# A change to a kernel

A Trainium2 kernel in raw Bass. Each change is traced through the code before it is run; then its result is given, and at the end why.

## The kernel

This version passes the check below. Parts that the changes do not touch are left out, as marked.

~~~python
import math
from contextlib import ExitStack
import concourse.bass as bass
import numpy as np
from concourse import mybir
F32 = mybir.dt.float32
F32R = mybir.dt.float32r
I32 = mybir.dt.int32
U32 = mybir.dt.uint32
ALU = mybir.AluOpType
ACT = mybir.ActivationFunctionType
AXX = mybir.AxisListType.X
P = 128
B, S, D = 16, 64, 512
TOK = B * S
NT = TOK // P
KC = D // P
HALF = TOK // 2
NH, HD = 32, 128
# ... lines 20 to 28 left out
OFF = -3.0e38
# ... lines 30 to 32 left out
NRAW = 2
def f32(ap):
    return ap.bitcast(F32)
def build_program(nc, io):
    ctx = ExitStack()
    def sb(stack, name, shape, dt=F32):
        return stack.enter_context(nc.sbuf_tensor("sb_" + name, shape, dt))
    def sem(name):
        return ctx.enter_context(nc.semaphore(name))
    xtok = sb(ctx, "xtok", [P, NT, D])
# ... lines 43 to 48 left out
    bankY = [ctx.enter_context(nc.psum_tensor(f"bankY{i}", [P, 512], F32)) for i in range(2)]
    bankO = ctx.enter_context(nc.psum_tensor("bankO", [P, 2, 512], F32))
    raw_of = {phase: [sem(f"{phase}_raw{i}") for i in range(NRAW)] for phase in "AGCEF"}
    def load_ahead(sp, w_low, blocks, w_raw, sources):
        sp.wait_ge(w_low, blocks)
        for i, (dst, src) in enumerate(sources):
            sp.dma_start(dst, src).then_inc(w_raw[i], 16)
    def group_sources(first):
        return [(raw[i][:], io["w_attn"][first * 10 + i]) for i in range(NRAW)]
    def high_part(dst, src):
        return nc.gpsimd.tensor_tensor(dst, src, zero[0:src.shape[0]].to_broadcast([src.shape[0], src.shape[1]]), ALU.add)
    def product(out, pairs, start=True, stop=True):
        for i, (lhs, rhs) in enumerate(pairs):
            last = nc.tensor.matmul(out, lhs, rhs, start=start and i == 0, stop=stop and i == len(pairs) - 1)
        return last
    def three(lhs, rhs):
        return [(lhs[0], rhs[0]), (lhs[0], rhs[1]), (lhs[1], rhs[0])]
    def window(kt, b, *lead):
        at = S + b * S - (S if b % 2 == 0 else 0)
        return kt[(*lead, slice(at, at + P))]
    ln_stat = sem("ln_stat"); ln_mean = sem("ln_mean"); ln_sqrt = sem("ln_sqrt"); ln_rstd = sem("ln_rstd"); ln_offset = sem("ln_offset")
    ln_norm = sem("ln_norm"); ln_last = sem("ln_last"); ln_tr = sem("ln_tr"); ln_high = sem("ln_high"); ln_low = sem("ln_low"); out_done = sem("out_done")
# ... lines 71 to 75 left out
    ln_banks = [bankT[0], bankT[1], bankA[0], bankA[1], bankY[0], bankY[1], bankT[0], bankT[1]]
    EARLY = range(4)
    def ln_roots(act, n, g):
        first, end = LN_GROUPS[g]
        act.wait_ge(ln_mean, n * NT + end)
        nc.scalar.activation(rstd[:, first:end], moments[:, first:end, 1], ACT.Sqrt, bias=epsilon[:]).then_inc(ln_sqrt, 1)
    def ln_scale(act, n, g):
        act.wait_ge(ln_offset, n * len(LN_GROUPS) + g + 1)
        for t in range(LN_GROUPS[g][0], min(LN_GROUPS[g][1], NT - 1)):
            nc.scalar.activation(xtok[:, t, :], xtok[:, t, :], ACT.Identity, bias=offset[:, t:t + 1], scale=rstd[:, t:t + 1]).then_inc(ln_norm, 1)
# ... lines 86 to 96 left out
    def ln_follow(dve, n, t, early=0):
        nc.vector.bn_stats(stats[:, t, :], xtok[:, t, :]).then_inc(ln_stat, 1)
# ... lines 99 to 107 left out
        if t == NT - 1:
            dve.wait_ge(ln_offset, (n + 1) * len(LN_GROUPS))
            nc.vector.tensor_scalar(xtok[:, t, :], xtok[:, t, :], rstd[:, t:t + 1], offset[:, t:t + 1], ALU.mult, ALU.add).then_inc(ln_last, 1)
    def ln_low_parts(dve, n, tiles=range(NT)):
        for t in tiles:
            dve.wait_ge(ln_high, n * NT + t + 1)
            nc.vector.tensor_tensor(xT[1][:, :, t * P:(t + 1) * P], ln_banks[t][:].rearrange("p (k c) -> p k c", k=KC),
                                    f32(xT[0][:, :, t * P:(t + 1) * P]), ALU.subtract).then_inc(ln_low, 1)
    def ln_high_parts(act, n, tiles=range(NT)):
        for t in tiles:
            act.wait_ge(ln_tr, n * NT + t + 1)
            nc.scalar.activation(xT[0][:, :, t * P:(t + 1) * P],
                                 ln_banks[t][:].rearrange("p (k c) -> p k c", k=KC), ACT.Copy).then_inc(ln_high, 1)
    def ln_tensor(pe, n, tiles=range(4, NT)):
        for t in tiles:
# ... lines 123 to 125 left out
            for k in range(KC):
                done = nc.tensor.transpose(ln_banks[t][:, k * P:(k + 1) * P], xtok[:, t, k * P:(k + 1) * P], ident[:])
            done.then_inc(ln_tr, 1)
    raw_small = [raw[0][:, i * FB:(i + 1) * FB] for i in range(NRAW)]
    def store(sp, n):
        for t in range(NT):
            wait_normalised(sp, n, t)
            sp.dma_start(io["out"][:, t, :], xtok[:, t, :]).then_inc(out_done, 16)
# ... lines 134 to 136 left out
    def softmax_stages(tag):
        return {k: sem(f"{tag}_{k}") for k in ("masked", "max", "sub", "exp", "sum", "inv", "prob")}
    def in_turns(*steps):
        steps = [s for s in steps if s]
        while steps:
            steps = [s for s in steps if next(s, steps) is not steps]
    UNITS = KC * NT
    HEADS = NH // KC
    LAST_CHUNK = UNITS - NT
    AHEAD = 3
# ... lines 147 to 153 stand in the diff
    t_ready = sem("A_tready"); pt_done = sem("A_ptdone"); o_ready = sem("A_oready"); o_done = sem("A_odone")
    e_high = sem("A_ehigh"); e_low = sem("A_elow"); o_high = sem("A_ohigh"); o_low = sem("A_olow")
    y_ready = sem("A_yready"); y_done = sem("A_ydone")
    with ExitStack() as mem:
        with ExitStack() as early:
            table_rows = sb(early, "table_rows", [P, NT, 2 * P])
        wqk = [sb(mem, f"Awqk{i}", [P, 2, KC, P], F32R) for i in range(2)]
        wbig = [sb(mem, f"Awbig{i}", [P, KC, D], F32R) for i in range(2)]
        V = sb(mem, "AV", [P, KC, B, P])
        with ExitStack() as early:
# ... lines 164 to 185 stand in the diff
            if kind == "v":
                return rawv[:, i, :], io["wv"][:, i * D:(i + 1) * D], [w[:, i, :] for w in wbig]
            at = raw[through_raw.index(x) % NRAW]
            if kind == "qk":
                return at[:, 0:D], io["wqk"][i // 2, i % 2], [w[:, i % 2].rearrange("p k n -> p (k n)") for w in wqk]
            if kind == "p":
                return at[:], io["wp"][:, i * BLK:(i + 1) * BLK], [w[:, i * BLK:(i + 1) * BLK] for w in flat(wbig)]
            return at[:], io["ctxT"][:, i, :], [c[:, i, :] for c in cT]
        banks_before = lambda c, i: (NT if c else 0) + 4 * c + i
        v_blocks = lambda rows, j: V[rows].rearrange("p c b (m j d) -> p (c b m) j d", j=2, d=A_HD)[:, :, j, :]
# ... lines 196 to 199 left out
        with nc.Block() as block:
            @block.sync
            def _(sp):
                def load(x):
                    at, src, _ = place(x)
                    if x[0] == "v":
                        sp.dma_start(at, src).then_inc(v_raw[x[1]], 16)
                        return
                    m = through_raw.index(x)
                    if m >= NRAW:
                        sp.wait_ge(w_low, order.index(through_raw[m - NRAW]) + 1)
                    sp.dma_start(at, src).then_inc(w_raw[m % NRAW], 16)
                def features(k):
                    sp.dma_start(rawx[:, k, :], io["xT"][:, k, :]).then_inc(in_xT[k], 16)
                load(("qk", 0))
                features(0)
                load(("qk", 1))
                features(1)
                for dst, name in ((bqk, "bqk"), (own, "own")):
                    sp.dma_start(dst[:], io[name]).then_inc(first, 16)
                features(2)
                features(3)
                for k in range(KC):
# ... lines 223 to 229 stand in the diff
                    load(x)
                load_ahead(sp, w_low, len(order), raw_of["G"], group_sources(0))
            @block.gpsimd
            def _(pool):
# ... lines 234 to 240 stand in the diff
                        pool.wait_ge(v_raw[i], 16)
                    else:
                        m = through_raw.index(x)
# ... lines 244 to 251 stand in the diff
                    if x == ("qk", 1):
                        for z in qz:
                            nc.gpsimd.memset(z[:], 0.0).then_inc(zeroed, 1)
                    if x == ("v", KC - 1):
                        pool.wait_ge(zeroed, 4)
# ... lines 257 to 262 stand in the diff
                    nc.gpsimd.indirect_dma_start(out=table_rows[:, t, :], out_offset=None, in_=io["rope"],
                                                 in_offset=bass.IndirectOffsetOnAxis(ap=row[:, t:t + 1], axis=0)).then_inc(gathered, 16)
            @block.tensor
            def _(pe):
                for k in range(KC):
                    pe.wait_ge(in_low, k + 1)
                    for i in range(4):
                        if k == 0 and i < 2:
                            pe.wait_ge(w_low, order.index(("qk", i)) + 1)
                        done = product(kqbank[i], three([w[:, i % 2, k, :] for w in wqk], [w[:, k, i // 2 * HALF:(i // 2 + 1) * HALF] for w in xT]), start=k == 0, stop=k == KC - 1)
                        if k == KC - 1:
                            done.then_inc(a_ready, 1)
                def values(t):
                    if t >= 2:
                        v_drained(pe, t - 2)
                    for k in range(KC):
                        if t == 0:
                            pe.wait_ge(w_low, order.index(("v", k)) + 1)
                        done = product(bankT[t % 2][:], three([w[:, k, t * P:(t + 1) * P] for w in xT], [w[:, k, :] for w in wbig]), start=k == 0, stop=k == KC - 1)
                    done.then_inc(a_ready, 1)
                def project(c, i, chunks):
                    a, h = i % 2, i // 2
                    if 0 in chunks:
                        if h == 0:
                            pe.wait_ge(w_low, order.index(("qk", 2 * c + a)) + 1)
# ... lines 288 to 292 left out
                    done = product(bankY[a][:], [x for k in chunks for x in three([w[:, a, k, :] for w in wqk], [w[:, k, cols] for w in xT])],
                                   start=0 in chunks, stop=KC - 1 in chunks)
                    if KC - 1 in chunks:
                        done.then_inc(a_ready, 1)
# ... lines 297 to 307 left out
                def attend(n):
# ... lines 309 to 315 left out
                    if n >= LAST_CHUNK + 2:
                        pe.wait_ge(o_low, n - 1 - LAST_CHUNK)
                    elif n >= 2:
                        pe.wait_ge(o_done, n - 1)
                    pe.wait_ge(pt_done, n + 1)
                    for a in range(2):
                        for e in range(2):
                            for jj in range(2):
                                b, m = 2 * bp_ + e, jj + (0 if a == e else 2)
                                at = (2 * a + jj) * P + e * S
                                done = nc.tensor.matmul(bankO[32 * m:32 * m + 32, n % 2, e * S:(e + 1) * S], V[:, c, b, 32 * m:32 * m + 32],
                                                        pt[n % 2][:, at:at + S], start=True, stop=True)
                    done.then_inc(o_ready, 1)
                def output_early(t):
                    if t == 0:
                        pe.wait_ge(w_low, order.index(("p", 1)) + 1)
                    if t < 2:
                        pe.wait_ge((k_moved, q_done)[t], 6 * KC)
# ... lines 334 to 348 stand in the diff
                        pe.wait_ge(pt_done, n - 1)
                    else:
                        v_drained(pe, NT - 2 + n)
                    for i in range(4):
                        done = nc.tensor.transpose(bankT[n % 2][:, i * P:(i + 1) * P], sc[n % 3][:, 2 * i:2 * i + 2, :].rearrange("p j k -> p (j k)"), ident[:])
                    done.then_inc(t_ready, 1)
                    if n + AHEAD < UNITS:
                        scores(n + AHEAD)
                    if n < LAST_CHUNK:
                        project(n // NT + 1, n % NT // 2, (range(0, 2), range(2, 4))[n % 2])
                    else:
                        output_early(n - LAST_CHUNK)
                        if n > LAST_CHUNK:
                            output_last(n - LAST_CHUNK - 1)
# ... lines 363 to 366 left out
            def _(act):
                for k in range(KC):
                    act.wait_ge(in_xT[k], 16)
                    nc.scalar.activation(xT[0][:, k, :], rawx[:, k, :], ACT.Copy).then_inc(in_high, 1)
                def values(t):
                    act.wait_ge(a_ready, 4 + t + 1)
                    for e in range(2):
                        for j, rows in enumerate((LOW, HIGH)):
                            nc.scalar.activation(V[rows, :, 2 * t + e, :].rearrange("p c (m j d) -> p c m j d", j=2, d=A_HD)[:, :, :, j, :],
                                                 bankT[t % 2][e * S:(e + 1) * S].rearrange("p (c m j d) -> p c m j d", c=KC, j=2, d=A_HD)[:, :, :, j, :],
                                                 ACT.Copy).then_inc(v_late, 1)
                def keys(c, h):
                    act.wait_ge(a_ready, banks_before(c, 2 * h) + 1)
                    if c or h:
                        act.wait_ge(k_done, 4 * (2 * c + h))
                    src = kqbank[0 if c else 2 * h].rearrange("p (r e s) -> p r e s", e=2, s=S)
# ... lines 383 to 388 stand in the diff
                    for j in range(4):
                        nc.scalar.activation(kd[h][:, :, j, :], kt[:].rearrange("p r e s -> p (r e) s"), ACT.Copy, scale=own[:, j:j + 1]).then_inc(k_done, 1)
                def queries(c, h):
                    act.wait_ge(a_ready, banks_before(c, 2 * h + 1) + 1)
                    if c:
                        act.wait_ge(s_ready, NT * (c - 1) + KC * (h + 1))
                    src = kqbank[1 if c else 2 * h + 1].rearrange("p (r e s) -> p r e s", e=2, s=S)
                    nc.scalar.activation(qz[h][LOW, :, 0:4:3, :], src[LOW], ACT.Identity, bias=bqk[LOW, 0, c:c + 1]).then_inc(q_done, 1)
                    for e in range(2):
                        nc.scalar.activation(qz[h][HIGH, :, 2 - e, :], src[HIGH, :, e, :], ACT.Identity, bias=bqk[HIGH, 0, c:c + 1]).then_inc(q_done, 1)
                def exp(n):
                    act.wait_ge(st["sub"], n + 1)
                    tile = sc[n % 3][:].rearrange("p j k -> p (j k)")
                    nc.scalar.activation(tile, tile, ACT.Exp).then_inc(st["exp"], 1)
                def move(n):
                    c, t = n // NT, n % NT
                    act.wait_ge(o_ready, n + 1)
                    src = bankO[:, n % 2, 0:P]
# ... lines 407 to 427 stand in the diff
                for t in range(5, NT):
                    values(t)
                for n in range(UNITS):
                    act.wait_ge(t_ready, n + 1)
                    if n >= 2:
                        act.wait_ge(o_ready, n - 1)
                    nc.scalar.activation(pt[n % 2][:], bankT[n % 2][:], ACT.Copy).then_inc(pt_done, 1)
                    if n:
# ... lines 436 to 448 stand in the diff
            def _(dve):
                nc.vector.memset(v_blocks(LOW, 1), 0.0).then_inc(v_zero, 1)
                for k in range(KC):
                    dve.wait_ge(in_high, k + 1)
                    nc.vector.tensor_tensor(xT[1][:, k, :], rawx[:, k, :], f32(xT[0][:, k, :]), ALU.subtract).then_inc(in_low, 1)
                def values(t):
                    dve.wait_ge(a_ready, 4 + t + 1)
                    for e in range(2):
                        for j, rows in enumerate((LOW, HIGH)):
                            nc.vector.tensor_copy(V[rows, :, 2 * t + e, :].rearrange("p c (m j d) -> p c m j d", j=2, d=A_HD)[:, :, :, j, :],
                                                  bankT[t % 2][e * S:(e + 1) * S].rearrange("p (c m j d) -> p c m j d", c=KC, j=2, d=A_HD)[:, :, :, j, :]).then_inc(v_early, 1)
                def front(n):
                    s3 = sc[n % 3][:]
# ... lines 462 to 467 stand in the diff
                    nc.vector.tensor_reduce(mx[:, n % 2, :], s3, AXX, ALU.max).then_inc(st["max"], 1)
                    yield
                    dve.wait_ge(st["max"], n + 1)
                    nc.vector.tensor_tensor(s3, s3, mx[:, n % 2, :].unsqueeze(2).to_broadcast([P, HEADS, S]), ALU.subtract).then_inc(st["sub"], 1)
                def back(n):
                    s3 = sc[n % 3][:]
                    dve.wait_ge(st["exp"], n + 1)
                    nc.vector.tensor_reduce(sm[:, n % 2, :], s3, AXX, ALU.add).then_inc(st["sum"], 1)
                    yield
                    dve.wait_ge(st["sum"], n + 1)
                    nc.vector.reciprocal(ri[:, n % 2, :], sm[:, n % 2, :]).then_inc(st["inv"], 1)
                    yield
                    dve.wait_ge(st["inv"], n + 1)
# ... lines 481 to 514 stand in the diff
                        residual(n - LAST_CHUNK - 1)
                low_last(NT - 1)
                residual(NT - 2)
                residual(NT - 1)
    SLOTS = 2 * NT
    KEYS_AT = SLOTS - 3
    VALUES_AT = {10: 4, 12: 5, 14: 6, 15: 7}
    def slot_banks(u, final):
        banks = []
        if u + 2 < SLOTS or not final:
            banks.append(("S", u + 2))
        if u in VALUES_AT and not final:
            banks.append(("V", VALUES_AT[u]))
# ... lines 528 to 534 left out
    START = [("V", n) for n in range(4)] + [("K", n) for n in range(4)] + [("Q", n) for n in range(4)] + [("Q", 4), ("S", 0), ("S", 1), ("Q", 5)]
    TURN = [x for u in range(SLOTS) for x in slot_banks(u, False)]
    LAST = [x for u in range(SLOTS) for x in slot_banks(u, True)]
    only_qk = lambda order: [x for x in order if x[0] in "QK"]
# ... lines 539 to 543 left out
    class Part:
        def __init__(self, it, order, blocks):
            started = order is not START
            self.it, self.order, self.blocks, self.final = it, order, blocks, order is LAST
# ... lines 548 to 550 left out
        def bank(self, x):
            return self.banks + (self.order.index(x) if x in self.order else -1)
        def qk(self, x):
            return self.qks + (only_qk(self.order).index(x) if x in self.order else -1)
        def buffer(self, x):
            return (self.order.index(x) if x in self.order else -1) % 2
        def swap(self, x):
            return (only_qk(self.order).index(x) if x in self.order else -1) % 2
        def block(self, name):
            return self.weights + self.blocks.index(name) + 1
# ... lines 561 to 563 left out
    group_names = ("w_high", "w_low", "padded", "a_ready", "swapped", "roped", "turned", "qk_done", "v_done",
                   "t_ready", "pt_done", "o_ready", "o_high", "o_low", "wo_used", "y_ready", "y_done")
    group_sems = [raw_of["G"], softmax_stages("G")] + [sem("G_" + name) for name in group_names]
    tabled = sem("G_tabled"); flipped = sem("G_flipped"); bounded = sem("G_bounded"); in_bound = sem("G_inbound")
    def grouped_attention(tag, norm, first, source, rope, following):
        w_raw, st, w_high, w_low, padded, a_ready, swapped, roped, turned, qk_done, v_done, \
            t_ready, pt_done, o_ready, o_high, o_low, wo_used, y_ready, y_done = group_sems
        final = first + NPAIR - 1
        with ExitStack() as mem:
# ... lines 573 to 581 left out
            V = sb(mem, f"{tag}V", [P, NT, 2 * HD])
            sc = [sb(mem, f"{tag}sc{i}", [P, 2, 2, S]) for i in range(4)]
# ... lines 584 to 595 left out
            dst = {"k": [w[:].rearrange("p h k n -> p (h k n)") for w in wk], "v": [w[:].rearrange("p k n -> p (k n)") for w in wv]}
            for i, (q, o) in enumerate(zip(halves(wq, "p h k n -> p (h k n)"), halves(wo, "p h n -> p (h n)"))):
                dst[f"q{i}"] = dst[f"q{i + 2}"] = q
                dst[f"o{i}"] = dst[f"o{i + 2}"] = o
# ... lines 600 to 616 left out
            with nc.Block() as block:
                @block.sync
                def _(sp):
                    if rope:
                        sp.dma_start(mask[:], io["mask"]).then_inc(in_bound, 16)
                    else:
                        sp.dma_start(bound[:], io["causal"]).then_inc(in_bound, 16)
                    def load(part):
                        for n in range(len(part.blocks)):
                            at = part.weights + n
                            if part.order is START and n < NRAW:
                                continue
                            sp.wait_ge(w_low, at - 1)
                            src = io["w_attn"][at] if part.order is not TURN else io["w_attn"][bass.ds(at, 1)].rearrange("a p c -> p (a c)")
                            sp.dma_start(raw[n % 2][:], src).then_inc(w_raw[n % 2], 16)
# ... lines 632 to 634 left out
                def _(pool):
                    part = Part(first, START, START_BLOCKS)
                    for n, name in enumerate(START_BLOCKS):
                        pool.wait_ge(w_raw[n % 2], (part.weights + n - n % 2) * 8 + 16)
                        high_part(dst[name][0], raw[n % 2][:]).then_inc(w_high, 1)
                        pool.wait_ge(w_high, part.weights + n + 1)
                        nc.gpsimd.tensor_tensor(dst[name][1], raw[n % 2][:], f32(dst[name][0]), ALU.subtract).then_inc(w_low, 1)
# ... lines 642 to 644 left out
                def _(pe):
# ... lines 646 to 655 left out
                    def wait_drained(part, x):
                        kind, n = x
# ... lines 658 to 661 left out
                        else:
                            pe.wait_ge(roped if rope else qk_done, part.qk(x) + 1)
                    def take(part, x):
                        at = part.order.index(x)
                        if at >= 2:
                            wait_drained(part, part.order[at - 2])
                        elif part.order is not START:
                            wait_drained(part, ("Q", 5) if at else ("S", 1))
                            if at == 0:
                                wait_drained(part, ("V", 3))
                        return bankA[part.buffer(x)]
                    def project(part, x):
                        bank, (kind, n) = take(part, x), x
                        if part.order is START and not (rope and kind in "KV"):
                            tiles = {"V": max(2 * n + 2, 4), "K": NT // 2 * (n % 2 + 1), "Q": NT // 2 * (n // 4 + 1), "S": NT // 2}[kind]
# ... lines 677 to 695 left out
                        else:
                            t, j = n % NT, n // NT % 2
                            if n % 4 == 0:
                                needed = ("K", 7) if n == SLOTS else ("Q", n // NT * 8 + (3 if t == 0 else 7))
                                pe.wait_ge(qk_done, part.qk(needed) + 1)
                            for hp in range(2):
                                for b in range(2):
                                    at = (hp * 2 + b) * P
                                    done = nc.tensor.matmul(bank[:, at:at + P], qT[:, 2 * t + b, 2 * hp:2 * hp + 2, :].rearrange("p h q -> p (h q)"),
                                                            window(kt, 2 * t + b, slice(None), j), start=True, stop=True)
                        done.then_inc(a_ready, 1)
                    def output(part, u):
# ... lines 708 to 712 left out
                        if u % NT == NT - 1:
                            product(bankY[u % 2][:], pairs[:len(pairs) // 2], stop=False).then_inc(wo_used, 1)
                            product(bankY[u % 2][:], pairs[len(pairs) // 2:], start=False).then_inc(y_ready, 1)
                        else:
                            product(bankY[u % 2][:], pairs).then_inc(y_ready, 1)
# ... lines 718 to 729 left out
                    def start(part):
                        if rope:
                            pe.wait_ge(gathered, 16 * NT)
# ... lines 733 to 766 left out
                def half_of(x):
                    kind, n = x
# ... lines 769 to 773 left out
                def _(act):
# ... lines 775 to 777 left out
                    def queries_or_keys(part, x):
                        act.wait_ge(a_ready, part.bank(x) + 1)
                        if rope:
                            if part.order is not START or only_qk(START).index(x) >= 2:
                                act.wait_ge(qk_done, part.qk(x) - 1)
                            for i in range(2):
                                nc.scalar.activation(sw[part.swap(x)][64 * i:64 * i + 64, :], bankA[part.buffer(x)][64 - 64 * i:P - 64 * i, :], ACT.Copy).then_inc(swapped, 1)
                        else:
                            nc.scalar.activation(half_of(x)[0], bankA[part.buffer(x)][:].rearrange("p (b s) -> p b s", s=S), ACT.Copy).then_inc(qk_done, 1)
                    def values(part, n):
                        act.wait_ge(a_ready, part.bank(("V", n)) + 1)
                        i = n % 4 * 2
                        nc.scalar.activation(V[:, i:i + 2, :].rearrange("p t n -> p (t n)"), bankA[part.buffer(("V", n))][:], ACT.Copy).then_inc(v_done, 1)
# ... lines 791 to 794 left out
                    def weights_high(part, name):
                        if name not in part.blocks:
                            return
                        n = part.blocks.index(name)
                        if name in ("o0", "o2"):
                            act.wait_ge(wo_used, part.it * 2 + (1 if name == "o0" else 2))
                        elif name in ("o1", "o3"):
                            act.wait_ge(y_done, part.it * SLOTS + (2 if name == "o1" else NT + 2))
                        else:
                            used = {"q0": ("Q", 5), "q1": ("Q", 7), "k": ("Q", 5), "v": ("Q", 5), "q2": ("Q", 13), "q3": ("Q", 15)}[name]
                            act.wait_ge(a_ready, part.bank(used) + 1)
                        act.wait_ge(w_raw[n % 2], (part.weights + n - n % 2) * 8 + 16)
                        nc.scalar.activation(dst[name][0], raw[n % 2][:], ACT.Copy).then_inc(w_high, 1)
# ... lines 808 to 817 left out
                    def turn(part):
                        for u in range(SLOTS):
# ... lines 820 to 826 left out
                            nc.scalar.activation(pt[u % 2][:], bankT[u % 2][:, 0:GROUP * S], ACT.Copy).then_inc(pt_done, 1)
# ... lines 828 to 838 left out
                            if len(units) == 1:
                                nc.scalar.activation(of_unit(0, u), unit_bank(u), ACT.Copy).then_inc(o_high, 1)
                            elif units:
                                nc.scalar.activation(of_pair(0), pair_bank, ACT.Copy).then_inc(o_high, 2)
# ... lines 843 to 854 left out
                def _(dve):
# ... lines 856 to 860 left out
                    if rope:
                        def to_table(*tiles):
                            for t in tiles:
                                dve.wait_ge(flipped, t + 1)
                                nc.vector.tensor_copy(table[:, :, t * P:(t + 1) * P], bankO[:, t % 2, 0:2 * P].rearrange("p (a c) -> p a c", a=2)).then_inc(tabled, 1)
# ... lines 866 to 871 left out
                        nc.vector.tensor_tensor(bound[:], bound[:], hidden[:], ALU.add).then_inc(bounded, 1)
# ... lines 873 to 875 left out
                    def rotate(part, *banks):
                        for x in banks:
                            to, h = half_of(x)
                            half, b = slice(h * HALF, (h + 1) * HALF), sw[part.swap(x)]
                            dve.wait_ge(swapped, part.qk(x) * 2 + 2)
# ... lines 881 to 884 left out
                            dve.wait_ge(roped, part.qk(x) + 1)
                            dve.wait_ge(turned, part.qk(x) + 1)
                            nc.vector.tensor_tensor(to, to, b[:].rearrange("p (b s) -> p b s", s=S), ALU.add).then_inc(qk_done, 1)
                            yield
                    def front(part, u):
                        s3 = sc[u % 4][:].rearrange("p a b k -> p a (b k)")
                        s4 = sc[u % 4][:].rearrange("p a b k -> p (a b) k")
                        dve.wait_ge(a_ready, part.bank(("S", u)) + 1)
                        nc.vector.tensor_tensor(s3, bankA[part.buffer(("S", u))][:].rearrange("p (a c) -> p a c", a=2)[:, :, S:S + P],
                                                bound_of(u).unsqueeze(1).to_broadcast([P, 2, P]), ALU.min).then_inc(st["masked"], 1)
# ... lines 895 to 899 left out
                        nc.vector.tensor_tensor(s4, s4, mx[:, u % 2, :].unsqueeze(2).to_broadcast([P, 4, S]), ALU.subtract).then_inc(st["sub"], 1)
                    def back(part, u):
                        s4 = sc[u % 4][:].rearrange("p a b k -> p (a b) k")
                        dve.wait_ge(st["exp"], part.unit(u) + 1)
                        nc.vector.tensor_reduce(sm[:, u % 2, :], s4, AXX, ALU.add).then_inc(st["sum"], 1)
# ... lines 905 to 909 left out
                        nc.vector.tensor_tensor(s4, s4, ri[:, u % 2, :].unsqueeze(2).to_broadcast([P, 4, S]), ALU.mult).then_inc(st["prob"], 1)
                    def residual(part, u):
                        t = u % NT
                        dve.wait_ge(y_ready, part.unit(u) + 1)
                        nc.vector.tensor_tensor(xtok[:, t, :], xtok[:, t, :], bankY[u % 2][:], ALU.add).then_inc(y_done, 1)
# ... lines 915 to 917 left out
                    def weights_low(part, name):
                        if name not in part.blocks:
                            return
                        n = part.blocks.index(name)
                        dve.wait_ge(w_high, part.weights + n + 1)
                        nc.vector.tensor_tensor(dst[name][1], raw[n % 2][:], f32(dst[name][0]), ALU.subtract).then_inc(w_low, 1)
# ... lines 924 to 930 left out
                    def turn(part):
                        for u in range(SLOTS):
# ... lines 933 to 942 left out
                            if units:
                                dve.wait_ge(o_high, part.unit(u) + 1)
                            if len(units) == 1:
                                nc.vector.tensor_tensor(of_unit(1, u), unit_bank(u), f32(of_unit(0, u)), ALU.subtract).then_inc(o_low, 1)
# ... lines 947 to 967 left out
    def split_block(pool, n, rows, cols, dst, raw, w_raw, w_high, w_low):
        src = raw[n % NRAW][0:rows, 0:cols]
# ... lines 970 to 973 left out
    w_raw = raw_of["C"]; w_high = sem("C_whigh"); w_low = sem("C_wlow")
    small = sem("C_small"); a_ready = sem("C_aready"); a_done = sem("C_adone"); route = sem("C_route"); route_exp = sem("C_rexp")
    t_ready = sem("C_tready"); m_high = sem("C_mhigh"); m_low = sem("C_mlow"); y_ready = sem("C_yready"); y_done = sem("C_ydone")
    ER = EXPERTS * RANK
    with ExitStack() as mem:
# ... lines 979 to 991 left out
        with nc.Block() as block:
            @block.sync
            def _(sp):
# ... lines 995 to 998 left out
            def _(pool):
# ... lines 1000 to 1002 left out
            def _(pe):
# ... lines 1004 to 1038 left out
            def _(act):
# ... lines 1040 to 1051 left out
            def add(dve, t):
# ... lines 1053 to 1057 left out
            def _(dve):
# ... lines 1059 to 1094 left out
    w_raw = raw_of["E"]; w_high = sem("E_whigh"); w_low = sem("E_wlow")
    small = sem("E_small"); a_ready = sem("E_aready"); q_done = sem("E_qdone"); s_ready = sem("E_sready"); st = softmax_stages("E")
    t_ready = sem("E_tready"); p_high = sem("E_phigh"); p_low = sem("E_plow"); y_ready = sem("E_yready"); y_done = sem("E_ydone")
    with ExitStack() as mem:
        w2 = [[sb(mem, f"Ew{a}{i}", [P, KC, KC, P], F32R) for i in range(2)] for a in range(2)]
        ft = [sb(mem, f"Eft{i}", [P, NT, D], F32R) for i in range(2)]
        qk = [sb(mem, f"Eqk{a}", [P, KC, TOK]) for a in range(2)]
        bias = sb(mem, "Ebias", [P, 2, KC]); same = sb(mem, "Esame", [P, P])
        sc = [sb(mem, f"Esc{i}", [P, 2, P]) for i in range(4)]
# ... lines 1104 to 1111 left out
        with nc.Block() as block:
            @block.sync
            def _(sp):
# ... lines 1115 to 1119 left out
            def _(pool):
# ... lines 1121 to 1123 left out
            def _(pe):
# ... lines 1125 to 1183 left out
            def _(act):
# ... lines 1185 to 1215 left out
            def _(dve):
# ... lines 1217 to 1257 left out
    w_raw = raw_of["F"]; w_high = sem("F_whigh"); w_low = sem("F_wlow")
    small = sem("F_small"); lr_ready = sem("F_lrready"); lr_high = sem("F_lrhigh"); lr_low = sem("F_lrlow")
    gu_ready = sem("F_guready"); scaled = sem("F_scaled"); g_sum = sem("F_gsum"); u_sum = sem("F_usum"); act_done = sem("F_act")
    d_moved = sem("F_dmoved"); d_sum = sem("F_dsum"); h_done = sem("F_h"); h_high = sem("F_hhigh"); h_low = sem("F_hlow"); d_ready = sem("F_dready")
    y_ready = sem("F_yready"); y_scaled = sem("F_yscaled"); y_sum = sem("F_ysum"); y_done = sem("F_ydone")
    NU = NI * 2
    with ExitStack() as mem:
# ... lines 1265 to 1290 left out
        with nc.Block() as block:
            @block.sync
            def _(sp):
# ... lines 1294 to 1298 left out
            def _(pool):
                for n, (_, rows, cols, kind, dst, i) in enumerate(blocks):
                    src = raw_small[n % 2][0:rows, 0:cols]
# ... lines 1302 to 1323 left out
            def _(pe):
# ... lines 1325 to 1367 left out
            def _(act):
# ... lines 1369 to 1401 left out
            def _(dve):
# ... lines 1403 to 1442 left out
def layouts(i):
# ... lines 1444 to 1461 left out
    bias = np.where(rel[None] <= 0, slopes[:, None, None] * rel[None].astype(np.float32), np.float32(OFF)).astype(np.float32)
# ... lines 1463 to 1516 left out
def kernel(**inputs):
# ... lines 1518 to 1521 left out
    io = {k: nc.dram_tensor("in_" + k, v.shape, mybir.dt.from_np(v.dtype), kind="ExternalInput").ap() for k, v in arrays.items()}
    io["out"] = nc.dram_tensor("out_dram", (P, NT, D), F32, kind="ExternalOutput").ap()
# ... lines 1524 to 1526 left out
~~~

## The check

Each version is built for the chip and then run in the instruction-level simulator with its race detector on. The run must end, and the outputs must be finite and agree with the reference within bounds. A version can fail by a data race, a semaphore race, a deadlock, NaN or inf, wrong values, a read of memory that it has not written, or a refusal by the build. The simulator fills memory that was never written with NaN and refuses most reads of bytes that still belong to an earlier tile.

## Change 1, to the kernel above

~~~diff
--- before.py
+++ after.py
@@ -147,7 +147,7 @@
     v_raw = [sem(f"A_vraw{k}") for k in range(KC)]; w_raw = raw_of["A"]
     w_high = sem("A_whigh"); w_low = sem("A_wlow"); zeroed = sem("A_zeroed"); v_zero = sem("A_vzero")
     in_xT = [sem(f"A_inxT{k}") for k in range(KC)]; in_high = sem("A_inhigh"); in_low = sem("A_inlow"); in_tok = sem("A_intok")
-    clamped = sem("A_clamped"); gathered = sem("A_gathered"); small = sem("A_small"); pbias = sem("A_pbias")
+    clamped = sem("A_clamped"); gathered = sem("A_gathered"); small = sem("A_small"); pbias = sem("A_pbias"); pones = sem("A_pones")
     a_ready = sem("A_aready"); v_early = sem("A_vearly"); v_late = sem("A_vlate"); first = sem("A_first")
     k_moved = sem("A_kmoved"); k_done = sem("A_kdone"); q_done = sem("A_qdone")
     s_ready = sem("A_sready"); st = softmax_stages("A")
@@ -164,22 +164,24 @@
             rawx = sb(early, "rawx", [P, KC, TOK])
             rawv = sb(early, "rawv", [P, KC, D])
         kd = [sb(mem, f"Akd{h}", [P, NT, 4, S]) for h in range(2)]
-        oS = [[sb(mem, f"AoS{i}{p}", [P, KC, P], F32R) for p in range(2)] for i in range(2)]
+        oS = [[sb(mem, f"AoS{i}{p}", [P, KC, P], F32R) for p in range(2)] for i in range(3)]
         qz = [sb(mem, f"Aqz{h}", [P, KC, 4, S]) for h in range(2)]
         kt = sb(mem, "Akt", [P, KC, 2, S])
         first_o = sb(mem, "AfirstO", [P, NT, P])
         alibi = sb(mem, "Aalibi", [P, KC, D])
-        bqk = sb(mem, "Abqk", [P, 2, KC]); bv = sb(mem, "Abv", [P, KC]); bp = sb(mem, "Abp", [P, D])
+        bqk = sb(mem, "Abqk", [P, 2, KC]); bv = sb(mem, "Abv", [P, KC]); ones = sb(mem, "Aones", [96, P], F32R); bp = sb(mem, "Abp", [96, D], F32R)
         pos = sb(mem, "Apos", [P, NT], I32); row = sb(mem, "Arow", [P, NT], U32)
         own = sb(mem, "Aown", [P, 4])
         sc = [sb(mem, f"Asc{i}", [P, HEADS, S]) for i in range(3)]
+        bpr = sc[2][:].rearrange("p j k -> p (j k)")
         pt = [sb(mem, f"Apt{i}", [P, D]) for i in range(2)]
         mx = sb(mem, "Amx", [P, 2, HEADS]); sm = sb(mem, "Asm", [P, 2, HEADS]); ri = sb(mem, "Ari", [P, 2, HEADS])
         kqbank = [bankY[0][:], bankY[1][:], bankO[:, 0, :], bankO[:, 1, :]]
         LOW, HIGH = slice(0, S), slice(S, P)
         flat = lambda ws: [w[:].rearrange("p k n -> p (k n)") for w in ws]
         order = [("qk", 0), ("qk", 1)] + [("v", k) for k in range(KC)] + [("c", 0), ("c", 1), ("qk", 2), ("qk", 3), ("c", 2), ("p", 0), ("p", 1)]
-        order += [("qk", i) for i in range(4, 2 * KC)] + [("c", 3)]
+        order += [("qk", 4), ("qk", 5), ("c", 3), ("qk", 6), ("qk", 7)]
+        IN_LOOP = {1: ("p", 0), 4: ("p", 1), 5: ("qk", 4), 8: ("qk", 5), 9: ("c", 3), 13: ("qk", 6), 16: ("qk", 7)}
         through_raw = [x for x in order if x[0] != "v"]
         def place(x):
             kind, i = x
@@ -223,7 +225,8 @@
                     load(("v", k))
                 for dst, name in ((bv, "bv"), (alibi, "alibi"), (ident, "ident"), (pos, "pos")):
                     sp.dma_start(dst[:], io[name]).then_inc(small, 16)
-                sp.dma_start(bp[:], io["bp"].to_broadcast([P, D])).then_inc(small, 16)
+                for r in (0, 32):
+                    sp.dma_start(bpr[r:r + 1], io["bp"]).then_inc(small, 16)
                 load(("c", 0))
                 sp.dma_start(xtok[:], io["x_tok"]).then_inc(in_tok, 16)
                 for x in through_raw[3:]:
@@ -234,7 +237,7 @@
                 nc.gpsimd.memset(zero[:], 0.0).then_inc(zeroed, 1)
                 nc.gpsimd.memset(epsilon[:], EPS).then_inc(zeroed, 1)
                 pool.wait_ge(zeroed, 2)
-                for n, x in enumerate(order):
+                for n, x in enumerate(order[:order.index(IN_LOOP[1])]):
                     kind, i = x
                     at, _, dst = place(x)
                     if kind == "v":
@@ -244,8 +247,6 @@
                         pool.wait_ge(w_raw[m % NRAW], 16 * (m // NRAW + 1))
                     if kind == "qk" and i >= 2:
                         pool.wait_ge(a_ready, banks_before(i // 2 - 1, 3 + i % 2))
-                    elif kind == "p" and i == 0:
-                        pool.wait_ge(a_ready, 4 + NT)
                     high_part(dst[0], at).then_inc(w_high, 1)
                     pool.wait_ge(w_high, n + 1)
                     nc.gpsimd.tensor_tensor(dst[1], at, f32(dst[0]), ALU.subtract).then_inc(w_low, 1)
@@ -257,6 +258,10 @@
                         pool.wait_ge(w_low, n + 1)
                         nc.gpsimd.memset(v_blocks(HIGH, 0), 0.0).then_inc(v_zero, 1)
                         pool.wait_ge(v_zero, 2)
+                        nc.gpsimd.memset(f32(ones[:]), 1.0).then_inc(pones, 1)
+                        pool.wait_ge(pones, 1)
+                        nc.gpsimd.memset(f32(bp[:]), 0.0).then_inc(pones, 1)
+                        pool.wait_ge(pones, 2)
                 pool.wait_ge(clamped, 1)
                 pool.wait_ge(a_ready, banks_before(KC, 0))
                 for t in range(NT):
@@ -334,15 +339,18 @@
                     else:
                         pe.wait_ge(y_done, t - 1)
                     pe.wait_ge(e_low, 2 * (t + 1))
-                    product(bankY[t % 2][:], [x for k in range(KC - 1) for x in three([w[:, k, :] for w in oS[t % 2]], [w[:, k, :] for w in wbig])], stop=False)
+                    if t == 0:
+                        pe.wait_ge(pbias, 3)
+                    product(bankY[t % 2][:], [(ones[:], bp[:])], stop=False)
+                    product(bankY[t % 2][:], [x for k in range(KC - 1) for x in three([w[:, k, :] for w in oS[t % 3]], [w[:, k, :] for w in wbig])], start=False, stop=False)
                 def output_last(t):
                     pe.wait_ge(o_low, t + 1)
-                    product(bankY[t % 2][:], three([w[:, KC - 1, :] for w in oS[t % 2]], [w[:, KC - 1, :] for w in wbig]), start=False).then_inc(y_ready, 1)
+                    product(bankY[t % 2][:], three([w[:, KC - 1, :] for w in oS[t % 3]], [w[:, KC - 1, :] for w in wbig]), start=False).then_inc(y_ready, 1)
                 for t in range(NT):
                     values(t)
                     if 3 <= t < 3 + AHEAD:
                         scores(t - 3)
-                pe.wait_ge(small, 80)
+                pe.wait_ge(small, 96)
                 for n in range(UNITS):
                     pe.wait_ge(st["prob"], n + 1)
                     if n >= 2:
@@ -383,6 +391,7 @@
                     nc.scalar.activation(kt[LOW], src[LOW], ACT.Identity, bias=bqk[LOW, 1, c:c + 1]).then_inc(k_moved, 1)
                     for e in range(2):
                         nc.scalar.activation(kt[HIGH, :, e, :], src[HIGH, :, 1 - e, :], ACT.Identity, bias=bqk[HIGH, 1, c:c + 1]).then_inc(k_moved, 1)
+                def keys_by_head(c, h):
                     act.wait_ge(k_moved, 3 * (2 * c + h + 1))
                     if c:
                         act.wait_ge(s_ready, NT * (c - 1) + KC * (h + 1))
@@ -407,21 +416,36 @@
                     if n < LAST_CHUNK:
                         nc.scalar.activation(V[:, c - 1, t, :] if c else first_o[:, t, :], src, ACT.Identity, bias=bv[:, c:c + 1]).then_inc(o_done, 1)
                     else:
-                        if t >= 2:
-                            act.wait_ge(y_ready, t - 1)
-                        nc.scalar.activation(oS[t % 2][0][:, c, :], src, ACT.Identity, bias=bv[:, c:c + 1]).then_inc(o_high, 1)
+                        if t >= 3:
+                            act.wait_ge(y_ready, t - 2)
+                        nc.scalar.activation(oS[t % 3][0][:, c, :], src, ACT.Identity, bias=bv[:, c:c + 1]).then_inc(o_high, 1)
                 def split_early(t):
-                    if t >= 2:
-                        act.wait_ge(y_ready, t - 1)
+                    if t >= 3:
+                        act.wait_ge(y_ready, t - 2)
                     act.wait_ge(o_done, LAST_CHUNK - NT + t + 1)
-                    nc.scalar.activation(oS[t % 2][0][:, 0, :], first_o[:, t, :], ACT.Copy).then_inc(e_high, 1)
-                    nc.scalar.activation(oS[t % 2][0][:, 1:KC - 1, :], V[:, 0:KC - 2, t, :], ACT.Copy).then_inc(e_high, 1)
+                    nc.scalar.activation(oS[t % 3][0][:, 0, :], first_o[:, t, :], ACT.Copy).then_inc(e_high, 1)
+                    nc.scalar.activation(oS[t % 3][0][:, 1:KC - 1, :], V[:, 0:KC - 2, t, :], ACT.Copy).then_inc(e_high, 1)
+                def weights_high(x):
+                    kind, i = x
+                    at, _, dst = place(x)
+                    m = through_raw.index(x)
+                    act.wait_ge(w_low, order.index(x))
+                    act.wait_ge(w_raw[m % NRAW], 16 * (m // NRAW + 1))
+                    if kind == "qk":
+                        act.wait_ge(a_ready, banks_before(i // 2 - 1, 3 + i % 2))
+                    elif kind == "p" and i == 0:
+                        act.wait_ge(a_ready, 4 + NT)
+                    nc.scalar.activation(dst[0], at, ACT.Copy).then_inc(w_high, 1)
                 act.wait_ge(first, 32)
                 act.wait_ge(zeroed, 4)
                 for h in range(2):
                     keys(0, h)
+                    keys_by_head(0, h)
                     queries(0, h)
-                act.wait_ge(small, 80)
+                act.wait_ge(small, 96)
+                act.wait_ge(pones, 2)
+                for r in (0, 32):
+                    nc.scalar.activation(bp[r:r + 1, :], bpr[r:r + 1, :], ACT.Copy).then_inc(pbias, 1)
                 exp(0)
                 values(4)
                 exp(1)
@@ -436,13 +460,17 @@
                         move(n - 1)
                     if n == UNITS - 2:
                         ln_roots(act, 0, 0)
+                    if n >= LAST_CHUNK - 1 and n - LAST_CHUNK + 1 < NT:
+                        split_early(n - LAST_CHUNK + 1)
                     if n + 2 < UNITS:
                         exp(n + 2)
+                    if n in IN_LOOP:
+                        weights_high(IN_LOOP[n])
                     if n % 2 == 0 and 2 <= n <= LAST_CHUNK:
                         c, i = (n - 2) // NT + 1, (n - 2) % NT // 2
                         (queries if i % 2 else keys)(c, i // 2)
-                    if n >= LAST_CHUNK - 1 and n - LAST_CHUNK + 1 < NT:
-                        split_early(n - LAST_CHUNK + 1)
+                    if n % 4 == 3 and n < LAST_CHUNK:
+                        keys_by_head(n // NT + 1, n % NT // 4)
                 move(UNITS - 1)
                 ln_rest(act, 0)
             @block.vector
@@ -462,6 +490,8 @@
                     dve.wait_ge(s_ready, n + 1)
                     if n >= 3:
                         dve.wait_ge(t_ready, n - 2)
+                    elif n == 2:
+                        dve.wait_ge(pbias, 3)
                     nc.vector.scalar_tensor_tensor(s3.rearrange("p j k -> p (j k)"), bankA[n % 2][:], 1.0 / A_HD, alibi[:, n // NT, :], ALU.mult, ALU.add).then_inc(st["masked"], 1)
                     yield
                     dve.wait_ge(st["masked"], n + 1)
@@ -481,34 +511,39 @@
                     nc.vector.tensor_tensor(s3, s3, ri[:, n % 2, :].unsqueeze(2).to_broadcast([P, HEADS, S]), ALU.mult).then_inc(st["prob"], 1)
                 def low_early(t):
                     dve.wait_ge(e_high, 2 * (t + 1))
-                    if t >= 2:
-                        dve.wait_ge(y_ready, t - 1)
-                    nc.vector.tensor_tensor(oS[t % 2][1][:, 0, :], first_o[:, t, :], f32(oS[t % 2][0][:, 0, :]), ALU.subtract).then_inc(e_low, 1)
-                    nc.vector.tensor_tensor(oS[t % 2][1][:, 1:KC - 1, :], V[:, 0:KC - 2, t, :], f32(oS[t % 2][0][:, 1:KC - 1, :]), ALU.subtract).then_inc(e_low, 1)
+                    if t >= 3:
+                        dve.wait_ge(y_ready, t - 2)
+                    nc.vector.tensor_tensor(oS[t % 3][1][:, 0, :], first_o[:, t, :], f32(oS[t % 3][0][:, 0, :]), ALU.subtract).then_inc(e_low, 1)
+                    nc.vector.tensor_tensor(oS[t % 3][1][:, 1:KC - 1, :], V[:, 0:KC - 2, t, :], f32(oS[t % 3][0][:, 1:KC - 1, :]), ALU.subtract).then_inc(e_low, 1)
                 def low_last(t):
                     dve.wait_ge(o_high, t + 1)
-                    nc.vector.scalar_tensor_tensor(oS[t % 2][1][:, KC - 1, :], bankO[:, t % 2, 0:P], bv[:, KC - 1:KC], f32(oS[t % 2][0][:, KC - 1, :]),
+                    nc.vector.scalar_tensor_tensor(oS[t % 3][1][:, KC - 1, :], bankO[:, t % 2, 0:P], bv[:, KC - 1:KC], f32(oS[t % 3][0][:, KC - 1, :]),
                                                    ALU.add, ALU.subtract).then_inc(o_low, 1)
                     dve.wait_ge(o_low, t + 1)
                 def residual(t):
                     dve.wait_ge(y_ready, t + 1)
-                    dve.wait_ge(pbias, t + 1)
                     nc.vector.tensor_tensor(xtok[:, t, :], xtok[:, t, :], bankY[t % 2][:], ALU.add).then_inc(y_done, 1)
                     dve.wait_ge(y_done, t + 1)
                     ln_follow(dve, 0, t)
-                dve.wait_ge(small, 80)
+                dve.wait_ge(small, 96)
                 nc.vector.tensor_scalar(row[:], pos[:], 0, ROPE_ROWS - 1, ALU.max, ALU.min).then_inc(clamped, 1)
                 for t in range(4):
                     values(t)
                 in_turns(front(0))
                 in_turns(front(1), back(0))
+                dve.wait_ge(pbias, 2)
+                nc.vector.tensor_tensor(bp[32:33, :], bpr[32:33, :], f32(bp[32:33, :]), ALU.subtract).then_inc(pbias, 1)
                 dve.wait_ge(in_tok, 16)
-                for t in range(NT):
-                    nc.vector.tensor_tensor(xtok[:, t, :], xtok[:, t, :], bp[:], ALU.add).then_inc(pbias, 1)
+                def weights_low(x):
+                    at, _, dst = place(x)
+                    dve.wait_ge(w_high, order.index(x) + 1)
+                    nc.vector.tensor_tensor(dst[1], at, f32(dst[0]), ALU.subtract).then_inc(w_low, 1)
                 for n in range(UNITS):
                     if n > LAST_CHUNK:
                         low_last(n - LAST_CHUNK - 1)
                     in_turns(front(n + 2) if n + 2 < UNITS else None, back(n + 1) if n + 1 < UNITS else None)
+                    if n - 1 in IN_LOOP:
+                        weights_low(IN_LOOP[n - 1])
                     if n >= LAST_CHUNK - 1 and n - LAST_CHUNK + 1 < NT:
                         low_early(n - LAST_CHUNK + 1)
                     if LAST_CHUNK < n < UNITS - 1:
~~~

### Trace

1. The diff, hunk by hunk.
- `pones` is added.
- `oS` goes from 2 to 3 pairs. `ones` is [96,P] F32R, `bp` becomes [96,D] F32R, and `bpr` is a view of `sc[2]`. `order` is rearranged and `IN_LOOP` is new.
- SP loads `bp` into rows 0 and 32 of `bpr`.
- Pool stops before `("p",0)`, drops the p wait, and memsets `ones` and `bp`.
- PE adds a bias matmul, `t % 3` slots and `small` 96.
- ACT splits `keys` into `keys` and `keys_by_head`, adds `weights_high`, makes the two `bp` copies, and moves `split_early` before `exp`.
- DVE adds a `pbias` wait in `front(2)`, the low row of `bp` and `weights_low`, and drops the bias add into `xtok`.

2. Semaphore `small`. The increments are bv, alibi, ident, pos and two rows: 6 × 16 = 96. All three printed waits say 96, so the count agrees.

3. Indices. `order` is qk0 0, qk1 1, v 2–5, c0 6, c1 7, qk2 8, qk3 9, c2 10, p0 11, p1 12, qk4 13, qk5 14, c3 15, qk6 16, qk7 17. Pool does 0–10, which is 11 blocks. ACT does seven, at n=1,4,5,8,9,13,16, and DVE does their low parts one trip later each, in the same order. The total is 18 = `len(order)`, which `load_ahead` awaits.

4. Can increments of `w_high` or `w_low` mix between engines? ACT waits `w_low >= order.index(x)`, 11 for p0, so Pool's last increment is past. DVE waits `w_high >= 12`, which only ACT can reach. Each later block waits for the previous low part. `act.wait_ge(w_low, order.index(x))` removes the doubt.

5. Overwrites by the moved splits. p0 goes into `wbig`: its `a_ready >= 12` wait is kept on ACT, and p1 follows it on ACT. qk4 waits `banks_before(1,3)` = 8+4+3 = 15, the count when project i=2 of chunk 1 ends. qk5 waits 16, qk6 19, qk7 20. DVE's low half follows ACT's `w_high`. Raw buffers: m=9 (qk4) loads after p0's low part (`w_low` 12), so neither reader is overrun.

6. Does ACT block on a PE trip that needs ACT? At n=5 ACT waits `a_ready` 15, which PE gives at the end of trip 5. That trip first runs `scores(8)`, which needs chunk 1 keys and queries of half 0. `keys_by_head(1,0)` runs at ACT n=3 and `queries(1,0)` at n=4, both earlier. PE trip 5 needs prob 6, hence exp(5), done at ACT n=3. `project` i=2 reuses `bankY[0]`, drained by `keys(1,0)` at n=2. No cycle is present.

7. n=4: p1 waits `w_low` 12 from DVE trip 2, whose back(3) needs exp(3) from ACT n=1. n=8: qk5 waits `w_low` 14 (DVE trip 6: front(8) needs PE trip 5, back(7) needs exp(7), ACT n=5) and `a_ready` 16 (PE trip 7). n=9: c3 waits `w_low` 15 from DVE trip 9, which needs exp(10) from n=8 and scores(11) from PE trip 8. PE trip 8's `project` needs qk4's low part, from DVE trip 6. All run forward.

8. n=13: qk6 needs PE trip 13; its `scores(16)` uses `keys_by_head(2,0)` (n=11) and `queries(2,0)` (n=12). n=16: qk7 needs `a_ready` 20 (PE trip 15) and `w_low` 17 (DVE trip 14). PE trip 16 wants qk6, and trip 18 wants qk7 from DVE trip 17. That also resolves.

9. Split keys. `keys_by_head` runs at n=3,7,...,23, one trip after each `keys` (2,6,...,22), and before the next `keys`, which waits `k_done` 4(2c+h). PE `scores(12)` is in trip 9, after n=7 and n=8; `scores(28)` is in trip 25, after n=23 and n=24. `kd` is overwritten after `s_ready` 4 for (1,0) and 8 for (1,1). The old data is used up.

10. `split_early(t)` at n=t+23 before `exp(n+2)`. For t=3, n=26, it waits `y_ready` 1, from `output_last(0)` in PE trip 25. That needs `low_last(0)` at the head of DVE trip 25, which needs `move(24)`, at ACT n=25 before its `exp`. PE trip 25 also runs `output_early(1)`, needing `low_early(1)` from DVE trip 24. For t=7, n=30, `y_ready` 5 comes from PE trip 29, with `low_last(4)` and `move(28)` at ACT n=29. In general ACT trip n needs PE trip n-1 only, so the earlier place does not close a loop.

11. Slots. `oS[t%3]` is rewritten for t=3 by ACT after `y_ready` 1, meaning `output_last(0)` has read slot 0. `low_early` has the same wait, and `low_last` follows `o_high`, whose producer waited. PE, ACT and DVE all index `t % 3`.

12. Overlay. `rawx` (16 KiB) and `rawv` (8 KiB) are released before `kd` (16 KiB) and `oS` (now 12 KiB). The `oS` part over `rawv` is first written at n=23, long after Pool's v splits. `sc[2]`, `ones` and `bp` come after `oS`, beyond 24 KiB, so the early DMA into `bpr` does not meet `rawv`.

13. Bias rows. SP writes `bpr` rows 0 and 32. Pool zeroes `bp` (`pones` 2). ACT waits `small` 96 and `pones` 2, then copies both rows (`pbias` 1, 2). DVE waits `pbias` 2 and turns row 32 into the low part (`pbias` 3). PE waits 3. Could `front(2)` overwrite `bpr` first? `dve.wait_ge(pbias, 3)` prevents it. ACT reaches the copies without any loop dependency: Pool's memsets follow ("v",3) and, through `v_zero` 2, DVE's memset of `v_blocks(LOW, 1)`, both ahead of the loop. Both DVE inputs start at partition 32, the same quadrant.

14. Value. `ones`ᵀ times `bp` gives high plus low of the bias in each token row; rows 1–31, 33–63 and 64–95 are zero. The bias matmul starts the `bankY` group; the next product has `start=False, stop=False`, and `output_last` ends it. The bank wait precedes the new matmul. The `xtok` add of `bp` is gone, so the bias is counted once.

15. Legality. Operands are 96 partitions from 0, F32R, N=512: one bank. Pool memsets touch SBUF only. The memset of `ones` goes through `f32(...)`; the value 1.0 is exact, but whether the builder demands an F32R-typed producer is a thing the Trainium skill does not say.

16. Space. Phase A: wqk 8192, wbig 16384, V 32768, kd 16384, oS 12288, qz 8192, kt 2048, first_o 4096, alibi 8192, ones and bp 2560, sc 6144, pt 4096, small ones 320: 121,664. Most of the lasting tiles are declared in left-out lines; xtok 16384, plus xT and cT at 32768 each, raw 8192 and about 840 (shapes partly inferred), would bring 212,616 against the skill's about 208 KiB on trn2. That is tight, but on this estimate it fits; the exact total cannot be formed.

17. `table_rows` overlays `wqk`. Pool gathers after `a_ready` 24, all projections, and those PE reads waited for the ACT and DVE writes. The last writers are ordered.

18. Weighing. No race, cycle or miscount emerged. The riskiest new access is `bpr` inside `sc[2]`, closed by `dve.wait_ge(pbias, 3)` in `front(2)`. What remains open is a build refusal, over space or the `ones` memset. The forecast is a pass.

Verdict before the run: it passes the check (chance of passing: 75 in 100).

### Result

The version passed the check. It also gave the right result on a Trainium2 chip.

## Why change 1 passed

A near version failed with a data race:

~~~text
RaceCondition: Single-core race (core 0)
WRITE(sb_Asc2) without proper synchronization with prior op READ(sb_Asc2) which is DVE instruction #32, but this WRITE is only synchronized with DVE instructions through #29.
Prior Instruction I-1794 : DVE TensorTensor wait:S[A_pbias]>=2 out=[dt.float32r@sb_Abp_set+16384:[[512, 1], [1, 512]]] in=[dt.float32@sb_Asc2_set+16384:[[512, 1], [1, 512]], dt.float32@sb_Abp_set+16384:[[512, 1], [1, 512]]] op=AluOpType.subtract  update:S[A_pbias]++1
[cut]
~~~

From that version to this one:

~~~diff
--- before.py
+++ after.py
@@ -491,4 +491,6 @@
                     if n >= 3:
                         dve.wait_ge(t_ready, n - 2)
+                    elif n == 2:
+                        dve.wait_ge(pbias, 3)
                     nc.vector.scalar_tensor_tensor(s3.rearrange("p j k -> p (j k)"), bankA[n % 2][:], 1.0 / A_HD, alibi[:, n // NT, :], ALU.mult, ALU.add).then_inc(st["masked"], 1)
                     yield
~~~

`bpr` is a view of `sc[2]`, so the staged bias lies in the tile that `front(2)` overwrites with the masked scores of unit 2. For `n >= 3` the `t_ready` wait covers reuse of the slot; unit 2, whose front runs in DVE trip 0, had no wait of that kind. The added `elif n == 2: dve.wait_ge(pbias, 3)` is that wait. `pbias` reaches 2 with ACT's two row copies and 3 only when the DVE low-row subtract completes, so all reads of the staged rows are over.

The near version lacks just those two lines. Its message names the prior read as I-1794, a DVE TensorTensor subtract reading `sb_Asc2` at offset 16384, which is 32 × 512, row 32: `bpr[32:33, :]`. The write was ordered only through DVE #29, the read is #32. The message does not print the writer; it is likely `front(2)`'s `scalar_tensor_tensor`. ACT's reads were already ordered, by `dve.wait_ge(pbias, 2)` in front of the subtract.

The rule comes from the message: program order on DVE does not order a later write behind an earlier read. The Trainium skill says that a same-engine read-after-write on VectorE needs a wait, and does not say this for a write after a read. The near version's effect on a chip: not run.

The trace in hindsight. The forecast was right. Step 13 decided it and step 18 named the same access and line: `dve.wait_ge(pbias, 3)` in `front(2)`, whose removal gives the race.

Step 10 is false in "ACT trip n needs PE trip n-1 only": each ACT trip starts with `act.wait_ge(t_ready, n + 1)`, which the transposes of PE trip n meet, and at n=5 it waits `a_ready` 15, from PE trip 5. For `split_early` at n=26 and n=30, `y_ready` 1 and 5 do come from PE trips 25 and 29, so its conclusion stands.

Step 16's full total rested on left-out shapes. The pass settles its space doubt and step 15's doubt over the memset of `ones`.

To carry over. When a staging buffer is laid over a rotating compute tile, check that a wait or an explicit drain orders the tile's first overwrite after the last staged read, even where both run on the Vector engine.
